# A change to a kernel

A Trainium2 kernel in raw Bass for eight cores. Each change is traced through the code before it is run; then its result is given, and at the end why.

## The inputs

From the reference program:

~~~python
kernel_name = 'mk_sandwich_d1_jaxref_4096_2bb5d5'
def setup_inputs(seed: int = 0):
    np.random.seed(seed)
    _w = jnp.asarray
    def _L0_attn_setup():
        import jax, jax.numpy as jnp
        import numpy as np
        B, S, HID = (1, 2048, 4096)
        H, HK, D = (32, 8, 128)
        L = D // 4
        key = jax.random.key(seed)
        ks = jax.random.split(key, 7)
        s = 0.02
        return {'hidden_states': jax.random.normal(ks[0], (B, S, HID), jnp.float32), 'Wq': jax.random.normal(ks[1], (H * D, HID), jnp.float32) * s, 'Wk_down': jax.random.normal(ks[2], (HK * L, HID), jnp.float32) * s, 'Wv_down': jax.random.normal(ks[3], (HK * L, HID), jnp.float32) * s, 'Wk_up': jax.random.normal(ks[4], (HK * D, HK * L), jnp.float32) * s, 'Wv_up': jax.random.normal(ks[5], (HK * D, HK * L), jnp.float32) * s, 'Wo': jax.random.normal(ks[6], (HID, H * D), jnp.float32) * s}
    _L0_attn_in = _L0_attn_setup()
    def _L0_ffn_setup():
        import jax, jax.numpy as jnp
        import numpy as np
        R = 16
        NUM_EXPERTS = 8
        TOP_K = 2
        LORA_ALPHA = 32
        SCALING = LORA_ALPHA / R
        key = jax.random.key(seed)
        ks = jax.random.split(key, 6)
        d_in, d_out = (4096, 4096)
        x = jax.random.normal(ks[0], (4, 2048, d_in), dtype=jnp.float32)
        W_base = jax.random.normal(ks[1], (d_out, d_in), dtype=jnp.float32) * 0.02
        b_base = jax.random.normal(ks[2], (d_out,), dtype=jnp.float32) * 0.02
        W_router = jax.random.normal(ks[3], (NUM_EXPERTS, d_in), dtype=jnp.float32) * 0.01
        A = jax.random.normal(ks[4], (NUM_EXPERTS, R, d_in), dtype=jnp.float32) * 0.02
        B = jax.random.normal(ks[5], (NUM_EXPERTS, d_out, R), dtype=jnp.float32) * 0.02
        return {'x': x, 'W_base': W_base, 'b_base': b_base, 'W_router': W_router, 'A': A, 'B': B}
    _L0_ffn_in = _L0_ffn_setup()
    _d = {
        "L0_attn_hidden_states": _L0_attn_in["hidden_states"],
        "L0_attn_Wq": _L0_attn_in["Wq"],
        "L0_attn_Wk_down": _L0_attn_in["Wk_down"],
        "L0_attn_Wv_down": _L0_attn_in["Wv_down"],
        "L0_attn_Wk_up": _L0_attn_in["Wk_up"],
        "L0_attn_Wv_up": _L0_attn_in["Wv_up"],
        "L0_attn_Wo": _L0_attn_in["Wo"],
        "L0_ffn_W_base": _L0_ffn_in["W_base"],
        "L0_ffn_b_base": _L0_ffn_in["b_base"],
        "L0_ffn_W_router": _L0_ffn_in["W_router"],
        "L0_ffn_A": _L0_ffn_in["A"],
        "L0_ffn_B": _L0_ffn_in["B"],
    }
    _x0 = _d["L0_attn_hidden_states"]
    _d["L0_attn_hidden_states"] = jax.random.normal(jax.random.fold_in(jax.random.key(seed), 1), (4, 2048, 4096), dtype=_x0.dtype)
    del _x0
    return _d
~~~

## The kernel

This version passes the check below. Parts that the changes do not touch are left out, as marked.

~~~python
import numpy as np
import ml_dtypes
import concourse.bass as bass
import concourse.mybir as mybir
from concourse.bass_utils import run_bass_kernel_spmd
from contextlib import ExitStack
F32 = mybir.dt.float32
BF16 = mybir.dt.bfloat16
I32 = mybir.dt.int32
AF = mybir.ActivationFunctionType
ALU = mybir.AluOpType
AX = mybir.AxisListType
AP = bass.AP
NPBF = ml_dtypes.bfloat16
D = 4096
S = 2048
HK, H, DH = 8, 32, 128
EPS = 1e-5
ISQ = float(1.0 / np.sqrt(128.0))
NSLOT = 12
KV0, KVS, KVC = 4096, 4112, 37120
class Sem:
    def __init__(self, handle):
        self.h, self.n = handle, 0
class Queue:
    def __init__(self, sem):
        self.sem, self.jobs, self.passed = sem, [], {}
    def _waits(self, tokens):
        need = {}
        for tok in tokens:
            if tok is not None and self.passed.get(tok[0], 0) < tok[1]:
                self.passed[tok[0]] = tok[1]
                need[tok[0]] = tok[1]
        return list(need.items())
    def do(self, fn, *after, tell=True):
        waits = self._waits(after)
        if tell:
            self.sem.n += 1
        self.jobs.append((waits, fn, (self.sem, 1) if tell else None))
        return (self.sem, self.sem.n) if tell else None
    def dma(self, fn, sem, *after):
        waits = self._waits(after)
        sem.n += 16
        self.jobs.append((waits, fn, (sem, 16)))
        return (sem, sem.n)
    def wait(self, *after):
        self.jobs.append((self._waits(after), None, None))
    def emit(self, eng):
        for waits, fn, sig in self.jobs:
            for sem, val in waits:
                eng.wait_ge(sem.h, val)
            if fn is not None:
                ins = fn(eng)
                if sig is not None:
                    ins.then_inc(sig[0].h, sig[1])
# ... lines 56 to 68 left out
class Program:
    def __init__(self):
# ... lines 71 to 73 left out
        ext = lambda n, s, d=F32, k="ExternalInput": nc.dram_tensor(n, s, d, kind=k).ap()
# ... lines 75 to 85 left out
        self.msk_h = ext("cst_mask", [128, 256], BF16)
        self.out_h = ext("out", [1024, D], F32, "ExternalOutput")
        base = 16512
        X, K, W, M = base, base + 65536, base + 139776, base + 188928
# ... lines 90 to 92 left out
        self.AU = at("AU", 32768, BF16, X)
        self.FU = at("FU", 32768, BF16, X)
        self.XT = at("XT", 32768, BF16, K)
        self.WKU = at("WKU", 4096, BF16, K)
# ... lines 97 to 100 left out
        self.WRA = at("WRA", 4352, BF16, K + 65536)
        self.XK = at("XK", 4096, BF16, K + 65536)
        self.RING = at("RING", 2048 * NSLOT, BF16, W)
        self.LAT = at("LAT", 8192, BF16, W + 8 * 4096)
# ... lines 105 to 128 left out
        self.PP = [self.stack.enter_context(nc.psum_tensor(f"ps{i}", [128, 1024], F32)) for i in range(4)]
        sem = lambda n: Sem(self.stack.enter_context(nc.semaphore(n)))
        self.PE, self.ACT, self.DVE, self.POOL, self.SP = (
            Queue(sem(n)) for n in ("s_pe", "s_act", "s_dve", "s_pool", "s_sp"))
        self.ring_sem = [sem(f"s_ring{i}") for i in range(NSLOT)]
# ... lines 134 to 137 left out
        self.xq_sem = [sem(f"s_own{i}") for i in range(8)]
        self.out_sem = [sem(f"s_out{i}") for i in range(7)]
        self.unit = 0
        self.landed = []
        self.free = {b: () for b in range(8)}
    def bk(self, b, off=0, n=512, rows=128):
        return self.PP[b // 2][0:rows, 512 * (b % 2) + off:512 * (b % 2) + off + n]
    def st(self, c, n=1):
        return self.ST[:, c:c + n]
    def next_unit(self, *after):
        n = self.unit
        if n >= 192:
            return
        self.unit += 1
        src = (self.wq_h, self.wo_h, self.wb_h)[n // 64][n % 64]
        slot = n % NSLOT
        self.landed.append(self.POOL.dma(
            lambda e: e.dma_start(out=self.RING[:, 2048 * slot:2048 * (slot + 1)], in_=src),
            self.ring_sem[slot], *after))
    def rsqrt_steps(self, v, y, t, n, *after):
        DVE = self.DVE
        V, Y, T = self.st(v, n), self.st(y, n), self.st(t, n)
        a = DVE.do(lambda e: e.tensor_scalar(out=V, in0=V, scalar1=EPS, scalar2=None, op0=ALU.add), *after)
        a = DVE.do(lambda e: e.tensor_scalar(out=Y.bitcast(I32), in0=V.bitcast(I32), scalar1=-0.5,
                                             scalar2=float(0x5F3759DF), op0=ALU.mult, op1=ALU.add), a)
        for _ in range(2):
            a = DVE.do(lambda e: e.tensor_tensor(out=T, in0=Y, in1=Y, op=ALU.mult), a)
            a = DVE.do(lambda e: e.tensor_tensor(out=T, in0=T, in1=V, op=ALU.mult), a)
            a = DVE.do(lambda e: e.tensor_scalar(out=T, in0=T, scalar1=-0.5, scalar2=1.5, op0=ALU.mult, op1=ALU.add), a)
            a = DVE.do(lambda e: e.tensor_tensor(out=Y, in0=Y, in1=T, op=ALU.mult), a)
        return a
    def consts(self):
        DVE = self.DVE
        self.ones = DVE.do(lambda e: e.memset(self.ONE[:], 1.0))
        self.ones_f = DVE.do(lambda e: e.memset(self.ONF[:], 1.0))
        DVE.do(lambda e: e.memset(self.st(0), EPS))
        self.eps = DVE.do(lambda e: e.memset(self.st(1), 1.0))
        clear = DVE.do(lambda e: e.memset(self.st(8, 4), 0.0))
        for i in range(4):
            self.masks = DVE.do(lambda e, i=i: e.memset(self.ST[32 * i:32 * i + 32, 8 + i:9 + i], 1.0 / 32), clear)
    def phase_a(self):
        PE, ACT, DVE, POOL, SP = self.PE, self.ACT, self.DVE, self.POOL, self.SP
        wkv_tok, x_tok, issued, piece = [], {}, [], {}
        def pace():
            return issued[-8] if len(issued) >= 8 else None
        def load_wkv(q):
            wkv_tok.append(POOL.dma(
                lambda e: e.dma_start(out=self.RING[:, 2048 * q:2048 * (q + 1)], in_=self.wkv_h[q]),
                self.ring_sem[q], pace()))
            issued.append(wkv_tok[-1])
        def x_place(s, q):
            t = self.XO if s < 2 else self.XT
            return t, 16384 * (s % 2) + 2048 * q
        def load_x(s, q):
            t, off = x_place(s, q)
            if (s, q) == (0, 7):
                for i in range(4):
                    piece[i] = POOL.dma(lambda e, i=i: e.dma_start(out=t[:, off + 512 * i:off + 512 * (i + 1)],
                                                                   in_=self.xt_h[7][:, 512 * i:512 * (i + 1)]),
                                        self.piece_sem[i], pace() if i == 0 else None)
                x_tok[s, q] = piece[3]
                issued.append(piece[3])
                return
            x_tok[s, q] = POOL.dma(lambda e: e.dma_start(out=t[:, off:off + 2048], in_=self.xt_h[8 * s + q]),
                                   self.x_sem[8 * s + q], pace())
            issued.append(x_tok[s, q])
# ... lines 204 to 207 left out
        def square(s, q):
            t, off = x_place(s, q)
            n = 8 * s + q
            half = 2048 * (n % 2)
            sq_tok[n] = ACT.do(lambda e: e.activation(out=self.SQ[:, half:half + 2048], in_=t[:, off:off + 2048],
                                                      func=AF.Square), x_tok[s, q], sq_used.get(n - 2),
                                *(piece.values() if n == 7 else ()))
        def kv_unit(s, q):
            t, off = x_place(s, q)
            order = ([(i, fc) for fc in range(4) for i in range(4)] if q == 0
                     else [(i, fc) for i in range(4) for fc in range(4)])
            for n, (i, fc) in enumerate(order):
                tok = PE.do(lambda e, i=i, fc=fc: e.matmul(
                    out=self.bk(fc), lhsT=self.RING[:, 2048 * q + 512 * i + 128 * fc:2048 * q + 512 * i + 128 * fc + 128],
                    rhs=t[:, off + 512 * i:off + 512 * (i + 1)], start=(q == 0 and i == 0), stop=(q == 7 and i == 3)),
                    wkv_tok[q], piece[i] if (s, q) == (0, 7) else x_tok[s, q], *(self.free[fc] if q == 0 and i == 0 else ()), tell=(n == 15))
            kv_tok[s, q] = tok
        def strip(b, i):
            return self.PP[b // 2][32 * i:32 * i + 32, 512 * (b % 2):512 * (b % 2) + 512]
        def sum_unit(s, q):
            t, off = x_place(s, q)
            b = 4 + 2 * (s % 2)
            for i in range(4):
                tok = PE.do(lambda e, i=i: e.matmul(out=strip(b, i), lhsT=self.ONE[:, 0:32],
                                                    rhs=t[:, off + 512 * i:off + 512 * (i + 1)], start=(q == 0), stop=(q == 7)),
                            self.ones, *(self.free[b] if q == 0 else ()), tell=(i == 3 and q == 7))
            return tok
        def sq_unit(s, q):
            b = 5 + 2 * (s % 2)
            n = 8 * s + q
            half = 2048 * (n % 2)
            for i in range(4):
                tok = PE.do(lambda e, i=i: e.matmul(out=strip(b, i), lhsT=self.ONE[:, 0:32],
                                                    rhs=self.SQ[:, half + 512 * i:half + 512 * (i + 1)],
                                                    start=(q == 0), stop=(q == 7)),
                            sq_tok[n], *(self.free[b] if q == 0 else ()), tell=(i == 3))
            sq_used[n] = tok
            return tok
        def colsum(q):
            for fc in range(4):
                for i in range(4):
                    col = 2048 * q + 512 * i + 128 * fc
                    tok = PE.do(lambda e, fc=fc, i=i, col=col: e.matmul(
                        out=self.bk(7, fc, 1), lhsT=self.RING[:, col:col + 128], rhs=self.ONE[:, 0:1],
                        start=(q == 0 and fc == 0 and i == 0), stop=(q == 7 and i == 3), skip_group_check=True),
                        self.ones, tell=(q == 7 and fc == 3 and i == 3))
            if q == 7:
                self.negcs = DVE.do(lambda e: e.tensor_scalar(out=self.st(4, 4), in0=self.bk(7, 0, 4), scalar1=-1.0,
                                                              scalar2=None, op0=ALU.mult), tok)
                self.free[7] = (self.negcs,)
        lat_done = []
        self.centred = self.mean_used = None
        raw, summed, spread = {}, {}, {}
        def hand_over(s, sum_tok, sq_tok_):
            b = 4 + 2 * (s % 2)
            used = spread.get(s - 1)
            def latents(*fcs):
                for fc in fcs:
                    raw[s, fc] = ACT.do(lambda e, fc=fc: e.activation(out=self.TMP[:, 512 * fc:512 * (fc + 1)], in_=self.bk(fc),
                                                                      func=AF.Copy), kv_tok[s, 7], lat_done[-1] if lat_done else None)
                    self.free[fc] = (raw[s, fc],)
            def strips(k, tok):
                summed[s, k] = ACT.do(lambda e: e.activation(out=self.SUM[:, 512 * k:512 * (k + 1)], in_=self.bk(b + k),
                                                             func=AF.Copy), tok, used)
# ... lines 272 to 275 left out
        def spread_sums(s):
            b = 4 + 2 * (s % 2)
            for k in range(2):
                tok = PE.do(lambda e, k=k: e.matmul(out=self.bk(b + k), lhsT=self.ONF[:], rhs=self.SUM[:, 512 * k:512 * (k + 1)],
                                                    start=True, stop=True), summed[s, k], self.ones_f, tell=(k == 1))
            spread[s] = tok
        def group_end(s):
# ... lines 283 to 286 left out
            mean = DVE.do(lambda e: e.tensor_scalar(out=self.MEAN[:], in0=self.bk(b), scalar1=1.0 / (32 * D), scalar2=None,
                                                    op0=ALU.mult), spread[s], busy, self.centred, self.mean_used)
            msq = DVE.do(lambda e: e.tensor_tensor(out=rs, in0=self.MEAN[:], in1=self.MEAN[:], op=ALU.mult), mean)
            var = DVE.do(lambda e: e.scalar_tensor_tensor(out=rs, in0=self.bk(b + 1), scalar=1.0 / (32 * D), in1=rs,
                                                          op0=ALU.mult, op1=ALU.subtract), msq)
            self.free[b], self.free[b + 1] = (mean,), (var,)
            tmp = []
            for fc in range(4):
                tmp.append(DVE.do(lambda e, fc=fc: e.scalar_tensor_tensor(
                    out=self.TMP[:, 512 * fc:512 * (fc + 1)], in0=self.MEAN[:], scalar=self.st(4 + fc),
                    in1=self.TMP[:, 512 * fc:512 * (fc + 1)], op0=ALU.mult, op1=ALU.add), mean, self.negcs, raw[s, fc]))
            self.mean_tok = mean
            return own, rs, mean, var, tmp
        def group_out(s, own, rs, mean, var, tmp):
            std = ACT.do(lambda e: e.activation(out=rs, in_=rs, func=AF.Sqrt, bias=self.st(0)), var, self.eps)
            rstd = DVE.do(lambda e: e.reciprocal(out=rs, in_=rs), std)
            for fc in range(4):
                for hp in range(2):
                    for jp in range(2):
                        rs_t, rs_off = (self.RSTD, 512 * s) if own else (self.RSO, 0)
                        row = 1024 if own else 512
                        lat = DVE.do(lambda e, fc=fc, hp=hp, jp=jp, rs_t=rs_t, rs_off=rs_off, row=row: e.tensor_tensor(
                            out=AP(self.LAT, 64 * jp * 8192 + (2 * fc + hp) * 1024 + 64 * s, [[8192, 64], [256, 4], [1, 64]]),
                            in0=AP(self.TMP, 64 * hp * 2048 + 512 * fc + jp, [[2048, 64], [2, 4], [8, 64]]),
                            in1=AP(rs_t, 64 * hp * row + rs_off + jp, [[row, 64], [2, 4], [8, 64]]),
                            op=ALU.mult), rstd, tmp[fc])
            lat_done.append(lat)
            if own:
# ... lines 315 to 321 left out
        def own_means(s):
            b = 4 + 2 * (s % 2)
            for k in range(4):
                tok = PE.do(lambda e, k=k: e.matmul(out=self.bk(b, k, 1), lhsT=self.MEAN[0:1, 128 * k:128 * (k + 1)],
                                                    rhs=self.ST[0:1, 1:2], start=True, stop=True),
                            self.mean_tok, self.eps, *self.free[b], tell=(k == 3))
            self.mean_used = tok
            DVE.do(lambda e: e.tensor_copy(out=self.st(144 + 4 * s, 4), in_=self.bk(b, 0, 4)), tok)
            neg = DVE.do(lambda e: e.tensor_scalar(out=self.st(64 + 4 * s, 4), in0=self.bk(b, 0, 4), scalar1=-1.0,
                                                   scalar2=None, op0=ALU.mult), tok)
            self.free[b] = (neg,)
        for s in range(4):
# ... lines 334 to 355 left out
            if s == 2:
                SP.dma(lambda e: e.dma_start(out=self.ID[:], in_=self.id_h[:]), self.cst_sem, tok)
                self.cst = SP.dma(lambda e: e.dma_start(out=self.MSK[:], in_=self.msk_h[:]), self.cst_sem)
            if s == 2:
                for k in range(2):
                    self.wku_tok = POOL.dma(lambda e, k=k: e.dma_start(out=self.WKU[:, 2048 * k:2048 * (k + 1)],
                                                                       in_=self.wku_h[k]), self.wku_sem, tok)
        def last_group():
            spread_sums(3)
            group_out(3, *group_end(3))
            ACT.do(lambda e: e.activation(out=self.st(23), in_=self.st(0), func=AF.Exp), self.eps)
            self.lat = lat_done[-1]
        self.last_group = last_group
    def q_mm(self, h, n, banks):
# ... lines 370 to 372 left out
        tok = self.PE.do(lambda e: e.matmul(out=self.bk(banks[half]), lhsT=self.RING[:, col:col + 128],
                                            rhs=self.XO[:, 16384 * half + 512 * ic:16384 * half + 512 * (ic + 1)],
                                            start=(ic == 0), stop=(ic == 31)),
                         self.landed[u], self.centred, *(self.free[banks[half]] if ic == 0 else ()),
                         tell=(ic == 31 or n == 47))
# ... lines 378 to 382 left out
        if ic == 31:
            sl = 1024 * (h % 3) + 512 * half
            ev = self.DVE.do(lambda e: e.tensor_tensor(
                out=self.QT[:, sl:sl + 512], in0=self.bk(banks[half]), in1=self.RSTD[:, 512 * half:512 * (half + 1)],
                op=ALU.mult), tok, self.lat, self.rstd_own, self.q_used.get(h - 3))
            self.free[banks[half]] = (ev,)
            self.q_ev[h, half] = ev
    def sq_place(self, slot):
        return (self.QSQ if slot < 2 else self.QSK)[:, 512 * (slot % 2):512 * (slot % 2) + 512]
    def square(self, slot, src, *after):
        self.sq_tok[slot] = self.ACT.do(lambda e: e.activation(out=self.sq_place(slot), in_=src, func=AF.Square),
                                        self.qsq_used[slot], self.lat, *after)
    def norms(self, n, b):
        PE, DVE = self.PE, self.DVE
        ps, off = self.PP[b // 2], 512 * (b % 2)
        for i in range(n):
            tok = PE.do(lambda e, i=i: e.matmul(out=ps[32 * i:32 * i + 32, off:off + 512], lhsT=self.ONE[:, 0:32],
# ... lines 400 to 405 left out
        self.free[b] = (got,)
        self.diag = DVE.do(lambda e: e.tensor_tensor(out=self.ST[:, 12:14].bitcast(BF16), in0=AP(self.ST, 22, [[208, 128], [0, 4]]),
                                                     in1=self.st(8, 4), op=ALU.mult), got, self.masks, self.diag_used)
    def largest(self, b, q_col, k_col=None):
        PE, DVE = self.PE, self.DVE
        tok = self.diag_used = PE.do(lambda e: e.matmul(out=self.bk(b, 0, 4), lhsT=self.ONE[:], rhs=self.ST[:, 12:14].bitcast(BF16),
                                                        start=True, stop=True), self.diag, *self.free[b])
        got = DVE.do(lambda e: e.reduce_max(out=self.st(q_col), in_=self.bk(b, 0, 2), axis=AX.X), tok, self.bound_done)
        if k_col is not None:
            got = DVE.do(lambda e: e.reduce_max(out=self.st(k_col), in_=self.bk(b, 2, 2), axis=AX.X), tok, self.kmax)
        self.free[b] = (got,)
        return got
    def key_max(self, g, tok):
        self.kmax = self.DVE.do(lambda e: e.tensor_tensor(out=self.st(20 + g % 2), in0=self.st(14), in1=self.st(15), op=ALU.max), tok)
    def bound(self, h, q_col, tok):
        b = 24 + h % 3
        a = self.DVE.do(lambda e: e.tensor_tensor(out=self.st(28), in0=self.st(q_col), in1=self.st(20 + (h // 4) % 2), op=ALU.mult),
                        tok, self.kmax, self.bound_done)
        a = self.DVE.do(lambda e: e.tensor_scalar(out=self.ST[:, 29:30].bitcast(I32), in0=self.ST[:, 28:29].bitcast(I32),
                                                  scalar1=0.5, scalar2=float(0x1FBD1DF5), op0=ALU.mult, op1=ALU.add), a)
        self.bound_tok[h] = self.bound_done = self.DVE.do(lambda e: e.tensor_scalar(
            out=self.st(b), in0=self.st(29), scalar1=-1.05 * ISQ, scalar2=None, op0=ALU.mult), a,
            self.exp_tok.get(20 * (h - 3) + 19))
    def q_src(self, h, half):
        off = 1024 * (h % 3) + 512 * half
        return self.QT[:, off:off + 512]
    def k_src(self, g, r):
        off = KV0 + KVS * g + 512 * r
        return self.KV[:, off:off + 512]
    def up(self):
        PE, ACT, DVE = self.PE, self.ACT, self.DVE
# ... lines 437 to 441 left out
        def evict(dst, b, tok):
            q = (ACT, DVE)[count[0] % 2]
            if q is ACT:
                done = ACT.do(lambda e: e.activation(out=dst, in_=b, func=AF.Copy), tok)
            else:
                done = DVE.do(lambda e: e.tensor_copy(out=dst, in_=b), tok)
            return done
        def key_tile(g, pr):
            b = banks[count[0] % 4]
            for jj in range(2):
                tok = PE.do(lambda e, jj=jj: e.matmul(
                    out=self.bk(b), lhsT=self.WKU[:, 1024 * jj + 128 * g:1024 * jj + 128 * (g + 1)],
                    rhs=AP(self.LAT, 2048 * pr + 256 * jj, [[8192, 128], [1024, 2], [1, 256]]),
                    start=(jj == 0), stop=(jj == 1)), self.lat, self.wku_tok, *self.free[b], tell=(jj == 1))
            self.k_tok[g, pr] = evict(self.k_src(g, pr), self.bk(b), tok)
            self.free[b] = (self.k_tok[g, pr],)
            count[0] += 1
        def value_tile(kc, vh):
# ... lines 460 to 467 left out
            self.v_tok[kc, vh] = evict(AP(self.KV, KV0 + KVS * 4 * vh + 2048 + 129 * kc, [[KVC, 128], [KVS, 4], [1, 128]]),
                                       AP(self.PP[b // 2], 512 * (b % 2), [[1024, 128], [128, 4], [1, 128]]), tok)
            self.free[b] = (self.v_tok[kc, vh],)
            count[0] += 1
# ... lines 472 to 475 left out
        for kc in range(16):
            n, r = kc // 4, kc % 4
            if n < 2 and r < 2:
                self.square(r, self.q_src(n, r), self.q_ev[n, r])
            elif n < 2:
                self.square(r, self.k_src(0, 2 * n + r - 2), self.k_tok[0, 2 * n + r - 2])
            for vh in range(2):
# ... lines 483 to 495 left out
    PVB = (2, 2, 2, 3, 3, 3, 6, 6)
    PVO = (0, 129, 258, 0, 129, 258, 0, 129)
    def phase_b(self):
        PE, ACT, DVE = self.PE, self.ACT, self.DVE
# ... lines 500 to 510 left out
        NU = len(units)
# ... lines 512 to 528 left out
        def soft(J):
# ... lines 530 to 533 left out
            self.exp_tok[J] = ACT.do(lambda e: e.activation(
                out=self.PRB[:, pb:pb + tot], in_=self.bk(J % 2, 0, tot), func=AF.Exp, bias=self.st(24 + h % 3), scale=ISQ),
                s_tok[J], self.bound_tok[h], pv_tok.get(J - 4))
            mask_tok[J] = self.exp_tok[J]
            if pieces[0][5]:
                n, ab = pieces[0][3], pieces[0][1]
                if len(pieces) == 1:
                    mask_tok[J] = DVE.do(lambda e: e.tensor_tensor(
                        out=self.PRB[:, pb:pb + 128], in0=self.PRB[:, pb:pb + 128],
                        in1=self.MSK[:, 128 * ab:128 * (ab + 1)], op=ALU.mult), self.exp_tok[J], self.cst)
                else:
                    mask_tok[J] = DVE.do(lambda e: e.tensor_tensor(
                        out=AP(self.PRB, pb, [[2048, 128], [n, 2], [1, 128]]), in0=AP(self.PRB, pb, [[2048, 128], [n, 2], [1, 128]]),
                        in1=AP(self.MSK, 0, [[256, 128], [128, 2], [1, 128]]), op=ALU.mult), self.exp_tok[J], self.cst)
        def values(J):
            h, u = divmod(J, NU)
# ... lines 550 to 562 left out
        def normalise(h, n, tok):
            b, b0, nb = ((2, 0, 3), (3, 3, 3), (6, 6, 2))[n]
            ps, po = self.PP[b // 2], 512 * (b % 2)
            r = DVE.do(lambda e: e.reciprocal(out=self.st(180 + b0, nb), in_=AP(ps, po + 128, [[1024, 128], [129, nb]])),
                       tok, on_tok.get((h - 1, n)))
            on_tok[h, n] = DVE.do(lambda e: e.tensor_tensor(
                out=AP(self.ON, 128 * b0, [[1024, 128], [128, nb], [1, 128]]),
                in0=AP(ps, po, [[1024, 128], [129, nb], [1, 128]]),
                in1=AP(self.ST, 180 + b0, [[208, 128], [1, nb], [0, 128]]), op=ALU.mult), r, turned.get((h - 1, n)))
            self.free[b] = (on_tok[h, n],)
        def turn(h, n):
            b0, nb = ((0, 3), (3, 3), (6, 2))[n]
            for k in range(nb):
                c = 128 * (b0 + k)
                tok = PE.do(lambda e, k=k, c=c: e.matmul(out=self.bk(7, 128 * k, 128), lhsT=self.ON[:, c:c + 128], rhs=self.ID[:],
                                                         start=True, stop=True),
                            on_tok[h, n], self.cst, *self.free[7], tell=(k == nb - 1))
            turned[h, n] = tok
            c = 1024 * h + 128 * b0
            at_tok[h, n] = DVE.do(lambda e: e.tensor_copy(out=self.AT[:, c:c + 128 * nb], in_=self.bk(7, 0, 128 * nb)), tok)
            self.free[7] = (at_tok[h, n],)
# ... lines 584 to 630 left out
        self.free[0], self.free[1] = (self.exp_tok[32 * NU - 2],), (self.exp_tok[32 * NU - 1],)
    TB = [4, 5, 0, 1, 2, 3, 6, 7]
    def load_xq(self, k, *after):
        t, c = divmod(k, 4)
        dst = self.xq_place(t, c)
        self.xq_tok[k] = self.SP.dma(lambda e: e.dma_start(out=dst, in_=self.xq_h[128 * t:128 * (t + 1), 1024 * c:1024 * (c + 1)]),
                                     self.xq_sem[k % 8], *after)
    def xq_place(self, t, c):
        return (self.STG if t % 2 else self.XQR)[:, 1024 * c:1024 * (c + 1)]
    def dense(self, t, u, og, A, n0, b, *after, tell=False, start, stop):
        n = n0 + 8 * og + u
        off = 2048 * (n % NSLOT)
        def four(e):
            for c in range(4):
                a = 1024 * (4 * u + c) + 128 * t
                ins = e.matmul(out=self.bk(b), lhsT=A[:, a:a + 128], rhs=self.RING[:, off + 512 * c:off + 512 * (c + 1)],
                               start=(start and c == 0), stop=(stop and c == 3))
            return ins
        return self.PE.do(four, self.landed[n], *after, *(self.free[b] if start else ()), tell=tell)
    def early(self, n, at_tok):
        u, t, c = n // 8, n // 4 % 2, n % 4
        a = 1024 * (4 * u + c) + 128 * t
        off = 2048 * ((64 + u) % NSLOT) + 512 * c
        b = self.TB[t]
        self.PE.do(lambda e: e.matmul(out=self.bk(b), lhsT=self.AT[:, a:a + 128], rhs=self.RING[:, off:off + 512],
                                      start=(u == 0 and c == 0), stop=False),
                   self.landed[64 + u], at_tok[4 * u + c, 2], *(self.free[b] if u == 0 and c == 0 else ()), tell=False)
    def phase_c(self):
        PE, ACT, DVE, SP, POOL = self.PE, self.ACT, self.DVE, self.SP, self.POOL
        self.xq_tok = {}
        for k in range(4):
            self.wra_tok = POOL.dma(lambda e, k=k: e.dma_start(out=self.WRA[:, 1088 * k:1088 * (k + 1)],
                                                               in_=self.wra_h[:, 1088 * k:1088 * (k + 1)]),
                                    self.wra_sem, self.pv_end)
        self.load_bt(0, self.pv_end)
        bn = {}
        def evict(t, og, b, tok):
            off = 4096 * t + 512 * og
            ev = ACT.do(lambda e: e.activation(out=self.AU[:, off:off + 512], in_=self.bk(b), func=AF.Copy), tok)
            self.free[b] = (ev,)
            c = 48 * t + 6 * og
            bn[t, og] = DVE.do(lambda e: e.bn_stats(out=self.BN[:, c:c + 6], in_=self.AU[:, off:off + 512]), ev)
        for og in range(7):
            for u in range(8):
                for t in range(2 if og == 0 and u < 7 else 0, 8):
# ... lines 676 to 679 left out
                    if t == 7 and og == 6 and u >= 4:
                        self.load_xq(u - 4, tok)
                    elif t == 7:
                        self.next_unit(tok)
                    if og == 0 and u == 0 and t in (3, 4):
                        self.turn(31, t - 2)
                        if t == 4:
                            for k in range(4, 8):
                                self.load_xq(k, self.turned[31, 2])
        self.sqs_end = None
        self.turned_tok, self.x2_ready, self.added = {}, {}, {}
        squared, cen = {}, {}
        def stats(t):
            a = DVE.do(lambda e: e.bn_aggr(out=self.st(32 + 2 * t, 2), in_=self.BN[:, 48 * t:48 * (t + 1)]), bn[t, 7])
            cen[t] = ACT.do(lambda e: e.activation(out=self.st(80 + t), in_=self.st(33 + 2 * t), func=AF.Sqrt, bias=self.st(0)), a)
        def centre(t):
            r = DVE.do(lambda e: e.reciprocal(out=self.st(48 + t), in_=self.st(80 + t)), cen[t])
            m = DVE.do(lambda e: e.tensor_tensor(out=self.st(56 + t), in0=self.st(32 + 2 * t), in1=self.st(48 + t), op=ALU.mult), r)
            c = DVE.do(lambda e: e.tensor_tensor(out=self.st(72 + t), in0=self.st(64 + t), in1=self.st(56 + t), op=ALU.subtract), m)
            cen[t] = DVE.do(lambda e: e.tensor_scalar(
                out=self.AU[:, 4096 * t:4096 * (t + 1)], in0=self.AU[:, 4096 * t:4096 * (t + 1)], scalar1=self.st(48 + t),
                scalar2=self.st(72 + t), op0=ALU.mult, op1=ALU.add), c, bn[t, 7])
        def add(t, k):
            off, n = 4096 * t + 1024 * k, 4 * t + k
            x = self.added[t, k] = DVE.do(lambda e: e.tensor_tensor(
                out=self.AU[:, off:off + 1024], in0=self.AU[:, off:off + 1024], in1=self.xq_place(t, k), op=ALU.add),
                cen[t], self.xq_tok[n])
            if t < 6:
                self.load_xq(n + 8, x)
            elif t == 6:
                self.next_unit(x)
        def squares(t, *ks):
            for k in ks:
                off, n = 4096 * t + 1024 * k, 4 * t + k
                squared[t] = self.sqs_end = ACT.do(lambda e, off=off, n=n: e.activation(
                    out=self.SQS[:], in_=self.AU[:, off:off + 1024], func=AF.Square, accum_out=self.st(112 + n)),
                    self.added[t, k], self.pv_end, self.sqs_end)
        def rstd(t0):
            a = DVE.do(lambda e: e.reduce_sum(out=self.st(152 + t0, 4), in_=AP(self.ST, 112 + 4 * t0, [[208, 128], [4, 4], [1, 4]]),
                                              axis=AX.X), squared[t0 + 3])
            a = DVE.do(lambda e: e.tensor_scalar(out=self.st(152 + t0, 4), in0=self.st(152 + t0, 4), scalar1=1.0 / D,
                                                 scalar2=None, op0=ALU.mult), a)
            self.r2_tok[t0] = self.rsqrt_steps(152 + t0, 160 + t0, 168 + t0, 4, a)
        def turn(t, f, pair):
            b = 2 * pair
            def eight(e):
                for k in range(8):
                    off = 4096 * t + 128 * (8 * f + k)
                    ins = e.matmul(out=self.PP[pair][:, 128 * k:128 * (k + 1)], lhsT=self.AU[:, off:off + 128], rhs=self.ID[:],
                                   start=True, stop=True)
                return ins
            tok = PE.do(eight, self.added[t, f], *self.free[b], *self.free[b + 1])
            dst = AP(self.X3T, 8192 * f + 128 * t, [[32768, 128], [1024, 8], [1, 128]])
            src = AP(self.PP[pair], 0, [[1024, 128], [128, 8], [1, 128]])
            if t == 7:
                got = DVE.do(lambda e: e.tensor_copy(out=dst, in_=src), tok)
            else:
                got = ACT.do(lambda e: e.activation(out=dst, in_=src, func=AF.Copy), tok)
            self.free[b] = self.free[b + 1] = (got,)
            self.turned_tok[t, f] = got
        self.turn2, self.squares = turn, squares
        owed = []
        for t in range(8):
            for u in range(8):
                tok = self.dense(t, u, 7, self.AT, 64, 4 + t % 4, start=(u == 0), stop=(u == 7), tell=(u == 7 or t == 7))
                if t == 7:
                    owed.append(tok)
                if t >= 1:
                    if u == 0:
                        stats(t - 1)
                        if t >= 2:
                            add(t - 2, 3)
                        centre(t - 1)
                    elif u in (1, 2, 3):
                        add(t - 1, u - 1)
                if t >= 2 and u % 2 == 1:
                    turn(t - 2, u // 2, u // 2 % 2)
                if t >= 3 and u in (3, 5):
                    squares(t - 3, u // 2 - 1)
            evict(t, 7, 4 + t % 4, tok)
        stats(7)
        add(6, 3)
        centre(7)
        for k in range(4):
            add(7, k)
        for tok in owed:
            self.next_unit(tok)
        self.rstd = rstd
    def load_bt(self, og, *after):
        b = 1024 * (og % 2)
        sem = self.bt_sem[og % 2]
        self.POOL.dma(lambda e: e.dma_start(out=self.BT[:, b:b + 512], in_=self.bt_h[:, 512 * og:512 * (og + 1)]), sem, *after)
        self.bt_tok[og] = self.POOL.dma(lambda e: e.dma_start(out=self.BT[:, b + 512:b + 1024],
                                                              in_=AP(self.bb_h.tensor, 512 * og, [[0, 128], [1, 512]])), sem, *after)
    TD = [4, 5, 6, 7, 0, 1, 2, 3]
    def phase_d(self):
        PE, ACT, DVE, SP, POOL = self.PE, self.ACT, self.DVE, self.SP, self.POOL
        routed, hw_ready, hwt = {}, {}, {}
        bn, loraed = {}, {}
        place = lambda t, b0: (b0 + t % 4 // 2, 136 * (t % 2))
        def router(t, b0):
            b, off = place(t, b0)
            def mms(e):
                for ic in range(32):
                    ins = e.matmul(out=self.bk(b, off, 136), lhsT=self.X3T[:, 1024 * ic + 128 * t:1024 * ic + 128 * (t + 1)],
                                   rhs=self.WRA[:, 136 * ic:136 * (ic + 1)], start=(ic == 0), stop=(ic == 31))
                return ins
            routed[t] = self.router_end = PE.do(mms, *(self.turned_tok[t, f] for f in range(4)), self.wra_tok, *self.free[b])
        def experts(t0, b0):
            L = 32 * t0
            lg, mx, ex, cw = (AP(self.SML, L + 32 * k, [[256, 128], [8, 4], [1, 8]]) for k in range(4))
            top = lambda n: AP(self.SML, L + 32 + n, [[256, 128], [8, 4], [0, 8]])
            for t in range(t0, t0 + 4):
                b, off = place(t, b0)
                a = DVE.do(lambda e, t=t, b=b, off=off: e.tensor_scalar(
                    out=self.SML[:, L + 8 * (t - t0):L + 8 * (t - t0) + 8], in0=self.bk(b, off, 8), scalar1=self.st(160 + t),
                    scalar2=None, op0=ALU.mult), routed[t0 + 3], self.r2_tok[t0], self.added[7, 3])
            for t in range(t0, t0 + 4):
                m = DVE.do(lambda e, t=t: e.max(out=self.SML[:, L + 32 + 8 * (t - t0):L + 40 + 8 * (t - t0)],
                                                in_=self.SML[:, L + 8 * (t - t0):L + 8 * (t - t0) + 8]), a)
            d = DVE.do(lambda e: e.tensor_tensor(out=ex, in0=lg, in1=top(0), op=ALU.subtract), m)
            x = ACT.do(lambda e: e.activation(out=ex, in_=ex, func=AF.Exp), d)
            g = DVE.do(lambda e: e.tensor_tensor(out=cw, in0=lg, in1=top(1), op=ALU.is_ge), m)
            c = DVE.do(lambda e: e.tensor_tensor(out=cw, in0=cw, in1=ex, op=ALU.mult), g, x)
            a = DVE.do(lambda e: e.reduce_sum(out=self.st(176 + t0, 4), in_=cw, axis=AX.X), c)
            a = DVE.do(lambda e: e.reciprocal(out=self.st(184 + t0, 4), in_=self.st(176 + t0, 4)), a)
            a = DVE.do(lambda e: e.scalar_tensor_tensor(out=cw, in0=cw, scalar=2.0, in1=AP(self.ST, 184 + t0, [[208, 128], [1, 4], [0, 8]]),
                                                        op0=ALU.mult, op1=ALU.mult), a)
            for t in range(t0, t0 + 4):
                b, off = place(t, b0)
                hw_ready[t] = DVE.do(lambda e, t=t, b=b, off=off: e.tensor_tensor(
                    out=AP(self.HWR, 128 * (t % 4), [[512, 128], [16, 8], [1, 16]]),
                    in0=AP(self.PP[b // 2], 512 * (b % 2) + off + 8, [[1024, 128], [16, 8], [1, 16]]),
                    in1=AP(self.SML, L + 96 + 8 * (t - t0), [[256, 128], [1, 8], [0, 16]]), op=ALU.mult), a, hwt.get(0))
            self.free[b0] = self.free[b0 + 1] = (hw_ready[t0 + 3],)
        def hw_turn(t0, b):
            for t in range(t0, t0 + 4):
                tok = PE.do(lambda e, t=t: e.matmul(out=self.bk(b, 128 * (t - t0), 128), lhsT=self.HWR[:, 128 * (t % 4):128 * (t % 4 + 1)],
                                                    rhs=self.ID[:], start=True, stop=True), hw_ready[t0 + 3], *self.free[b])
            hwt[t0] = ACT.do(lambda e: e.activation(out=self.HWT[:, 128 * t0:128 * (t0 + 4)], in_=self.bk(b), func=AF.Copy), tok)
            self.free[b] = (hwt[t0],)
        def lora_evict(t, og, b=None):
            b = self.TD[t] if b is None else b
            bt = 1024 * (og % 2)
            tok = PE.do(lambda e: e.matmul(out=self.bk(b), lhsT=self.HWT[:, 128 * t:128 * (t + 1)],
                                           rhs=self.BT[:, bt:bt + 512], start=False, stop=True), hwt[4 * (t // 4)], self.bt_tok[og])
            off, c = 4096 * t + 512 * og, 48 * t + 6 * og
            ev = DVE.do(lambda e: e.scalar_tensor_tensor(
                out=self.FU[:, off:off + 512], in0=self.bk(b), scalar=self.st(160 + t), in1=self.BT[:, bt + 512:bt + 1024],
                op0=ALU.mult, op1=ALU.add), tok, self.bt_tok[og], self.r2_tok[4 * (t // 4)], self.kept if (t, og) == (7, 0) else None)
            self.free[b] = (ev,)
            bn[t, og] = DVE.do(lambda e: e.bn_stats(out=self.BN[:, c:c + 6], in_=self.FU[:, off:off + 512]), ev)
            loraed[og] = ev
        def block(t, u, og, tell=False):
            return self.dense(t, u, og, self.X3T, 128, self.TD[t], *(self.turned_tok[t, f] for f in range(4)),
                              start=(u == 0), stop=False, tell=tell)
        for t in range(4):
            router(t, 2)
            self.turn2(6, t, 0)
        fills = {3: (7, 0), 6: (7, 1), 9: (7, 2), 12: (7, 3)}
        for n in range(32):
            block(n % 4, n // 4, 0)
            if n in fills:
                self.turn2(fills[n][0], fills[n][1], 0)
            if n in (0, 2, 4, 6):
                self.squares(n // 2, 2, 3)
            if n == 8:
                self.squares(4, 2, 3)
            if n in (13, 18):
                self.squares(5 + (n == 18), 0, 1, 2, 3)
            if n == 12:
                self.rstd(0)
            if n == 24:
                experts(0, 2)
        hw_turn(0, 2)
        self.squares(7, 0, 1, 2, 3)
        self.load_bt(1, self.sqs_end)
        for u in range(8):
            for t in range(4, 8):
                tok = block(t, u, 0, tell=(t == 7))
            self.next_unit(tok)
            if u == 0:
                for t in range(4):
                    lora_evict(t, 0)
                self.rstd(4)
            if u == 2:
                for t in range(4, 8):
                    router(t, 4)
                experts(4, 4)
                self.kept = DVE.do(lambda e: e.tensor_copy(out=self.XK[:], in_=self.AU[:, 4096 * 7:4096 * 8]),
                                   self.router_end, *(self.added[7, k] for k in range(4)))
            if u == 6:
                hw_turn(4, 4)
        for t in range(4, 8):
            lora_evict(t, 0)
        self.load_bt(2, loraed[0])
        add_tok = {}
        for og in range(1, 7):
            for u in range(8):
                for t in range(8):
                    tok = block(t, u, og, tell=(t == 7))
                    if u == 7:
                        lora_evict(t, og)
                self.next_unit(tok)
            if og + 2 < 8:
                self.load_bt(og + 2, loraed[og])
        spare = tok
        out_tok = {}
        y_tok = {}
        def stage(n):
            k = n % 7
            return self.STG[:, 1024 * k:1024 * (k + 1)] if k < 3 else self.OUT[:, 1024 * (k - 3):1024 * (k - 2)]
        def stats(t):
            a = DVE.do(lambda e: e.bn_aggr(out=self.st(32 + 2 * t, 2), in_=self.BN[:, 48 * t:48 * (t + 1)]), bn[t, 7])
            return ACT.do(lambda e: e.activation(out=self.st(80 + t), in_=self.st(33 + 2 * t), func=AF.Sqrt, bias=self.st(0)), a)
        def shift(t, std):
            r = DVE.do(lambda e: e.reciprocal(out=self.st(48 + t), in_=self.st(80 + t)), std)
            m = DVE.do(lambda e: e.tensor_tensor(out=self.st(56 + t), in0=self.st(32 + 2 * t), in1=self.st(48 + t), op=ALU.mult), r)
            c = DVE.do(lambda e: e.tensor_tensor(out=self.st(72 + t), in0=self.st(144 + t), in1=self.st(56 + t), op=ALU.subtract), m)
            if t == 7:
                for k in (1, 2, 3):
                    off = 4096 * t + 1024 * k
                    y_tok[t, k] = ACT.do(lambda e, off=off: e.activation(
                        out=self.FU[:, off:off + 1024], in_=self.FU[:, off:off + 1024], func=AF.Identity,
                        bias=self.st(72 + t), scale=self.st(48 + t)), c, bn[t, 7])
                off = 4096 * t
                y_tok[t, 0] = DVE.do(lambda e: e.tensor_scalar(
                    out=self.FU[:, off:off + 1024], in0=self.FU[:, off:off + 1024], scalar1=self.st(48 + t),
                    scalar2=self.st(72 + t), op0=ALU.mult, op1=ALU.add), c, bn[t, 7])
                return
            for hf in range(2):
                off = 4096 * t + 2048 * hf
                y_tok[t, 2 * hf] = y_tok[t, 2 * hf + 1] = ACT.do(lambda e, off=off: e.activation(
                    out=self.FU[:, off:off + 2048], in_=self.FU[:, off:off + 2048], func=AF.Identity,
                    bias=self.st(72 + t), scale=self.st(48 + t)), c, bn[t, 7])
        PAIRS = (0, 1, 3)
        def back(t, k):
            pair = PAIRS[(4 * t + k) % 3]
            b = 2 * pair
            def eight(e):
                for j in range(8):
                    c = 1024 * (8 * k + j) + 128 * t
                    ins = e.matmul(out=self.PP[pair][:, 128 * j:128 * (j + 1)], lhsT=self.X3T[:, c:c + 128], rhs=self.ID[:],
                                   start=True, stop=True)
                return ins
            return pair, PE.do(eight, *self.free[b], *self.free[b + 1])
        def add(t, k):
            n = 4 * t + k
            off, to = 4096 * t + 1024 * k, stage(n)
            if t == 7:
                add_tok[t, k] = DVE.do(lambda e: e.tensor_tensor(
                    out=to, in0=self.FU[:, off:off + 1024], in1=self.XK[:, 1024 * k:1024 * (k + 1)], op=ALU.add),
                    y_tok[t, k], self.kept, out_tok.get(n - 7), spare)
            else:
                pair, tok = back(t, k)
                add_tok[t, k] = DVE.do(lambda e: e.tensor_tensor(
                    out=to, in0=self.FU[:, off:off + 1024], in1=self.PP[pair][:], op=ALU.add),
                    y_tok[t, k], tok, out_tok.get(n - 7), spare)
                self.free[2 * pair] = self.free[2 * pair + 1] = (add_tok[t, k],)
            out_tok[n] = SP.dma(lambda e: e.dma_start(out=self.out_h[128 * t:128 * (t + 1), 1024 * k:1024 * (k + 1)], in_=to),
                                self.out_sem[n % 7], add_tok[t, k])
        for t in range(8):
            b = 4 + t % 2
            for u in range(8):
                self.dense(t, u, 7, self.X3T, 128, b, start=(u == 0), stop=False)
                if u == 1 and t >= 2:
                    add(t - 2, 2)
                if u == 1 and t >= 1:
                    shift(t - 1, std)
                if u == 2 and t >= 2:
                    add(t - 2, 3)
                if t == 7 and u >= 4:
                    add(6, u - 4)
                elif t >= 1 and u in (4, 6):
                    add(t - 1, u // 2 - 2)
            lora_evict(t, 7, b)
            std = stats(t)
        shift(7, std)
        for k in range(4):
            add(7, k)
        SP.wait(*(out_tok[n] for n in range(25, 32)))
    def build(self):
        self.bt_tok, self.r2_tok = {}, {}
        self.consts()
        self.phase_a()
        self.phase_b()
        self.phase_c()
        self.phase_d()
        with self.nc.Block() as block:
            block.tensor(self.PE.emit)
            block.scalar(self.ACT.emit)
            block.vector(self.DVE.emit)
            block.gpsimd(self.POOL.emit)
            block.sync(self.SP.emit)
        self.stack.close()
        return self.nc
def own_tokens(p):
    return np.concatenate([np.arange(128) + 128 * (2 * i + p) for i in range(8)])
def lay_weights(inputs):
    f32 = np.float32
    c = np.ascontiguousarray
    get = lambda n: np.asarray(inputs[n], f32)
    g = {}
    wk = get("L0_attn_Wk_down").reshape(8, 32, D)
    wv = get("L0_attn_Wv_down").reshape(8, 32, D)
    wkv = np.concatenate([wk, wv], axis=1).reshape(512, D)
    g["wkv"] = c(wkv.T.reshape(8, 4, 128, 512).transpose(0, 2, 1, 3)).reshape(8, 128, 2048)
    ku = get("L0_attn_Wk_up").T.reshape(2, 128, 1024).transpose(1, 0, 2).reshape(128, 2048)
    vu = get("L0_attn_Wv_up").T.reshape(2, 128, 1024).transpose(1, 0, 2).reshape(128, 2048)
    g["wkuv"] = c(np.stack([ku, vu]))
    wq = get("L0_attn_Wq").reshape(32, 128, 2, 16, 128)
    g["wq"] = c(wq.transpose(0, 2, 4, 3, 1)).reshape(64, 128, 2048)
    for name, key in (("wo", "L0_attn_Wo"), ("wb", "L0_ffn_W_base")):
        wo = get(key).reshape(8, 512, 8, 4, 128)
        g[name] = c(wo.transpose(0, 2, 4, 3, 1)).reshape(64, 128, 2048)
    ra = np.concatenate([get("L0_ffn_W_router"), get("L0_ffn_A").reshape(128, D)], axis=0)
    g["wra"] = c(ra.reshape(136, 32, 128).transpose(2, 1, 0)).reshape(128, 32 * 136)
    g["bt"] = c(get("L0_ffn_B").transpose(0, 2, 1).reshape(128, D))
    g["bb"] = c(get("L0_ffn_b_base"))
    g["cst_ident"] = np.eye(128, dtype=NPBF)
    return g
def make_mask(p):
    c = np.arange(128)
    q = 128 * p + np.arange(128)
    out = []
    for par in (p, 1 - p):
        row = 32 * (c // 16) + 16 * par + c % 16
        out.append((row[:, None] <= q[None, :]).astype(NPBF))
    return np.concatenate(out, axis=1)
def make_in_maps(inputs):
    x = np.asarray(inputs["L0_attn_hidden_states"], np.float32)
    g = lay_weights(inputs)
    maps = []
    for core in range(8):
        b, p = core // 2, core % 2
        m = dict(g)
        own, other = own_tokens(p), own_tokens(1 - p)
        xs = x[b][np.concatenate([own, other])]
        m["xt"] = np.ascontiguousarray(
            xs.reshape(4, 512, 8, 4, 128).transpose(0, 2, 4, 3, 1)).reshape(32, 128, 2048)
        m["xq"] = np.ascontiguousarray(xs[:1024])
        m["cst_mask"] = make_mask(p)
        maps.append(m)
    return maps
def kernel(**inputs):
    in_maps = make_in_maps(inputs)
    nc = Program().build()
    res = run_bass_kernel_spmd(nc, in_maps, core_ids=list(range(8)))
    out = np.empty((4, S, D), np.float32)
    for core in range(8):
        b, p = core // 2, core % 2
        out[b, own_tokens(p)] = res.results[core]["out"]
    return out
~~~

## The check

Each version is built for the chip and then run in the instruction-level simulator with its race detector on. The run must end, and the outputs must be finite and agree with the reference within bounds. A version can fail by a data race, a semaphore race, a deadlock, NaN or inf, wrong values, a read of memory that it has not written, or a refusal by the build. The simulator fills memory that was never written with NaN and refuses most reads of bytes that still belong to an earlier tile. The race detector takes semaphore waits and drains, with what follows from them, as order. Queue order serves between TensorE's matmuls and transposes, except in the row-tile case below; on another engine it does not order a compute instruction's write after an earlier compute instruction's read, whatever the distance. It also counts as data races, when nothing orders them, two engines on one PSUM bank and 32-partition quadrant, reads included; two matmuls from different row tiles of one tiling mode into one bank and quadrant; and two Pool instructions in which different Q7 cores both read or both write the same 16 partitions, the cores being counted from each operand's start partition. A wait on an engine's compute instruction covers its earlier compute instructions. Most reads of SBUF or PSUM bytes last written under another tensor's name are refused, padding included.

## Change 1, to the kernel above

~~~diff
--- before.py
+++ after.py
@@ -834,8 +834,8 @@
             return self.dense(t, u, og, self.X3T, 128, self.TD[t], *(self.turned_tok[t, f] for f in range(4)),
                               start=(u == 0), stop=False, tell=tell)
         for t in range(4):
+            self.turn2(6, t, 0)
             router(t, 2)
-            self.turn2(6, t, 0)
         fills = {3: (7, 0), 6: (7, 1), 9: (7, 2), 12: (7, 3)}
         for n in range(32):
             block(n % 4, n // 4, 0)
@@ -897,15 +897,17 @@
             m = DVE.do(lambda e: e.tensor_tensor(out=self.st(56 + t), in0=self.st(32 + 2 * t), in1=self.st(48 + t), op=ALU.mult), r)
             c = DVE.do(lambda e: e.tensor_tensor(out=self.st(72 + t), in0=self.st(144 + t), in1=self.st(56 + t), op=ALU.subtract), m)
             if t == 7:
-                for k in (1, 2, 3):
+                for k in (2, 3):
                     off = 4096 * t + 1024 * k
                     y_tok[t, k] = ACT.do(lambda e, off=off: e.activation(
                         out=self.FU[:, off:off + 1024], in_=self.FU[:, off:off + 1024], func=AF.Identity,
                         bias=self.st(72 + t), scale=self.st(48 + t)), c, bn[t, 7])
-                off = 4096 * t
-                y_tok[t, 0] = DVE.do(lambda e: e.tensor_scalar(
-                    out=self.FU[:, off:off + 1024], in0=self.FU[:, off:off + 1024], scalar1=self.st(48 + t),
-                    scalar2=self.st(72 + t), op0=ALU.mult, op1=ALU.add), c, bn[t, 7])
+                for k in (0, 1):
+                    off = 4096 * t + 1024 * k
+                    y_tok[t, k] = DVE.do(lambda e, off=off: e.tensor_scalar(
+                        out=self.FU[:, off:off + 1024], in0=self.FU[:, off:off + 1024], scalar1=self.st(48 + t),
+                        scalar2=self.st(72 + t), op0=ALU.mult, op1=ALU.add), c, bn[t, 7])
+                    add(t, k)
                 return
             for hf in range(2):
                 off = 4096 * t + 2048 * hf
@@ -927,15 +929,20 @@
             n = 4 * t + k
             off, to = 4096 * t + 1024 * k, stage(n)
             if t == 7:
-                add_tok[t, k] = DVE.do(lambda e: e.tensor_tensor(
-                    out=to, in0=self.FU[:, off:off + 1024], in1=self.XK[:, 1024 * k:1024 * (k + 1)], op=ALU.add),
-                    y_tok[t, k], self.kept, out_tok.get(n - 7), spare)
-            else:
-                pair, tok = back(t, k)
-                add_tok[t, k] = DVE.do(lambda e: e.tensor_tensor(
-                    out=to, in0=self.FU[:, off:off + 1024], in1=self.PP[pair][:], op=ALU.add),
-                    y_tok[t, k], tok, out_tok.get(n - 7), spare)
-                self.free[2 * pair] = self.free[2 * pair + 1] = (add_tok[t, k],)
+                for m in ((0, 512), (512, 1024)) if k == 3 else ((0, 1024),):
+                    add_tok[t, k] = DVE.do(lambda e, m=m: e.tensor_tensor(
+                        out=to[:, m[0]:m[1]], in0=self.FU[:, off + m[0]:off + m[1]],
+                        in1=self.XK[:, 1024 * k + m[0]:1024 * k + m[1]], op=ALU.add),
+                        y_tok[t, k], self.kept, out_tok.get(n - 7), spare)
+                    out_tok[n] = SP.dma(lambda e, m=m: e.dma_start(
+                        out=self.out_h[128 * t:128 * (t + 1), 1024 * k + m[0]:1024 * k + m[1]], in_=to[:, m[0]:m[1]]),
+                        self.out_sem[n % 7], add_tok[t, k])
+                return
+            pair, tok = back(t, k)
+            add_tok[t, k] = DVE.do(lambda e: e.tensor_tensor(
+                out=to, in0=self.FU[:, off:off + 1024], in1=self.PP[pair][:], op=ALU.add),
+                y_tok[t, k], tok, out_tok.get(n - 7), spare)
+            self.free[2 * pair] = self.free[2 * pair + 1] = (add_tok[t, k],)
             out_tok[n] = SP.dma(lambda e: e.dma_start(out=self.out_h[128 * t:128 * (t + 1), 1024 * k:1024 * (k + 1)], in_=to),
                                 self.out_sem[n % 7], add_tok[t, k])
         for t in range(8):
@@ -948,14 +955,15 @@
                     shift(t - 1, std)
                 if u == 2 and t >= 2:
                     add(t - 2, 3)
-                if t == 7 and u >= 4:
-                    add(6, u - 4)
+                if t == 7 and u >= 5:
+                    add(6, u - 5)
                 elif t >= 1 and u in (4, 6):
                     add(t - 1, u // 2 - 2)
             lora_evict(t, 7, b)
             std = stats(t)
+        add(6, 3)
         shift(7, std)
-        for k in range(4):
+        for k in (2, 3):
             add(7, k)
         SP.wait(*(out_tok[n] for n in range(25, 32)))
     def build(self):
~~~

### Trace

1. The diff, hunk by hunk.
 - Hunk 1: `self.turn2(6, t, 0)` moves ahead of `router(t, 2)`. Touches PP[0] (banks 0 and 1), router banks 2 and 3, X3T, AU and WRA.
 - Hunk 2: in `shift(7, ...)`, ACT scales FU columns k = 2, 3 only. DVE scales k = 0, 1, each followed by `add(t, k)`. Touches FU, ST, STG, XK.
 - Hunk 3: in `add` for t == 7, k == 3 is split into halves [0, 512) and [512, 1024), each with its own DMA on `out_sem[n % 7]`. The other tiles take the flattened path with the same calls.
 - Hunk 4: the t == 7 adds of tile 6 move from `u >= 4` with index `u - 4` to `u >= 5` with index `u - 5`. `add(6, 3)` comes after the loop, and the last loop is `for k in (2, 3)`. Touches OUT/STG stages, PP[0], PP[1], PP[3], out_sem and out_h.

2. Hunk 1, order on PE. For t = 0, `turn(6, 0, 0)` waits `self.added[6, 0]` and `free[0]`, `free[1]`. `added[6, 0]` is a DVE instruction queued in phase_c, and its inputs `cen[6]` and `xq_tok[24]` do not depend on any router. The last of these, `added[6, 3]`, is queued after `stats(7)`, which needs `bn[7, 7]` from the evict of tile 7. PE has already queued those matmuls. Is there a cycle? None: nothing in that chain waits on router output.

3. Hunk 1, data. The turn writes banks 0 and 1, and ACT copies them to X3T at 8192*f + 128*6. The router for t = 0..3 reads X3T at 1024*ic + 128*t, so tile 6 columns are disjoint from it. The router writes bank 2 (t = 0, 1) or 3 (t = 2, 3), which no pair-0 turn uses. `*self.free[b]` for banks 2 and 3 still holds the ACT copy of `turn(5, 3, 1)`, since the pair-0 turns change only free[0] and free[1]. `router(t)` keeps its own waits on `self.turned_tok[t, f]` and `self.wra_tok`. The swap is sound.

4. Hunk 2, names. `shift` now calls `add`, defined further down in phase_d. The first call of `shift` is in the loop after both definitions, so the closure resolves. `off` is bound as a default in both lambdas.

5. Hunk 2, order. DVE `tensor_scalar` on FU[28672:29696] waits `c, bn[t, 7]`. Token c follows m, which follows r, so st(55) and st(79) are written. `bn[7, 7]` is a lower DVE value covered by c. `add(7, 0)` then waits `y_tok[7, 0]`. ACT works on k = 2, 3 at disjoint columns. No gap appears here; all operands are SBUF operands on DVE or ACT.

6. Hunk 3, tile 7 staging. n = 28, 29, 30, 31 give stages 0, 1, 2, 3. Each add waits `out_tok.get(n - 7)`, that is 21, 22, 23, 24. For n = 31 both halves write OUT[0:512] and OUT[512:1024]. The first half waits `out_tok[24]`; the second relies on the recorded passed value on the same DVE queue. Their DMAs read disjoint halves and write disjoint columns of out_h.

7. Hunk 3, semaphore. Can a wait on `out_sem[3]` be met by the wrong increments? The two n = 31 DMAs both raise it, and the only later wait is `SP.wait(...)` with `out_tok[31]`, the full total. The wait for `out_tok[24]` precedes the add that gates the first n = 31 DMA, so no increment of 31 can meet it. The skill's DMA page warns about two in-flight DMAs on one semaphore with an intermediate wait; none lies between these two. This is clean.

8. Hunk 4, branches by hand. The code is `if t == 7 and u >= 5: add(6, u - 5)` and `elif t >= 1 and u in (4, 6): add(t - 1, u // 2 - 2)`. For t = 3: u = 4 gives add(2, 0), u = 6 gives add(2, 1), as before. For t = 7:
 - u = 1: add(5, 2), shift(6). u = 2: add(5, 3).
 - u = 4: the first test is now false, and the elif is true, so add(6, 0).
 - u = 5: add(6, 0).
 - u = 6: the first test holds, so add(6, 1).
 - u = 7: add(6, 2).
 - After the loop: add(6, 3).
 So `add(6, 0)` runs twice. Formerly u = 4 took the first branch, so it ran once.

9. Does the repeat collide? Both calls have n = 24, stage 24 % 7 = 3, so `to` is OUT[:, 0:1024]. The first call queues the DVE write and then a DMA with `in_=to` to out_h[768:896, 0:1024] on out_sem[3], after its add token. The second call runs `back(6, 0)` with PAIRS[0] = 0, and PE waits `free[0]`, `free[1]`, which is the first DVE add. PSUM is therefore ordered. The DVE add then waits `y_tok[6, 0]`, `tok`, `out_tok.get(n - 7)` and `spare`. With n - 7 = 17, the token is for the third user of out_sem[3] (n = 3, 10, 17, value 48). The first n = 24 DMA completes at 64, and nothing in the second add names 64.

10. Could another wait order it? Between the two adds DVE has no other instruction: u = 4 to u = 5 queues only one dense unit on PE and the second `back`. Dense waits on weights that landed, and PE never waits on out_sem. SP issues the second DMA after the second add's token only. So the DVE write of OUT[:, 0:1024] is unordered with the first DMA's read of the same bytes.

11. The destination collides as well. Two DMAs write out_h[768:896, 0:1024], both issued by SP with no wait on out_sem[3] between them. The skill's DMA page states that two DMAs on one engine or queue are not ordered and that the completion semaphore is the ordering available. Values would agree, since FU and X3T are unchanged and both adds compute the same sum, so wrong numbers are not expected.

12. Remaining effects of the repeat. `out_tok[24]` becomes value 80, and n = 31 ends at 112; the final wait asks for the total. `add_tok[6, 0]` refills free[0] and free[1], and add(6, 3), with index 27 % 3 = 0, waits on them. No deadlock follows.

13. Weighing. Hunks 1 to 3 close on their waits. Hunk 4 leaves u = 4 to the elif and issues tile 6, column block 0 twice, with an unguarded overwrite of a staging buffer under an outgoing DMA and two unordered writes of one DRAM region. It holds on every schedule because no wait exists. The forecast is a data race reported at the second `add(6, 0)`.

Verdict before the run: it fails with a data race (chance of passing: 3 in 100).

### Result

The version failed with a data race.

~~~text
RaceCondition: Single-core race (core 0)
WRITE(OUT_65) without proper synchronization with prior op READ(OUT_65) that updates s_out3 to 64, but this WRITE only waited on s_out3 >= 48. The prior op is SDMA packets on HWDGE queue of SP (qSPDynamicHW) engines 0,1,2,3,4,5,6,7,8,9,10,11,12,13,14,15 (#58 on engine 0).
Prior Instruction I-18753 :  SP DMACopy out=[dt.float32@out_set+3145728:[[4096, 128], [1, 1024]]] in=[dt.float32@OUT_65_set:[[4096, 128], [1, 1024]]] queue=qSPDynamicHW mode=Copy oob_is_err=True cce_op=AluOpType.bypass single_packet=False ant_dge_precooked=True  update:S[s_out3]+=16
Current Instruction I-18105 : DVE TensorTensor out=[dt.float32@OUT_65_set:[[4096, 128], [1, 1024]]] in=[dt.bfloat16@FU_45_set+24576:[[32768, 128], [1, 1024]], dt.float32@ps0_set:[[1024, 128], [1, 1024]]] op=AluOpType.add  update:S[s_dve]++1
~~~

## Trying a fix

Steps 8 to 10 found it: the write that waited on `s_out3 >= 48` is the repeated `add(6, 0)`, and the read raising it to 64 is the first call's DMA to `out_set+3145728`, row 768. A repair must keep tile 7 out of the `elif`.

~~~diff
--- before.py
+++ after.py
@@ -958,5 +958,5 @@
                 if t == 7 and u >= 5:
                     add(6, u - 5)
-                elif t >= 1 and u in (4, 6):
+                elif 1 <= t < 7 and u in (4, 6):
                     add(t - 1, u // 2 - 2)
             lora_evict(t, 7, b)
~~~

At t = 7, u = 4 now queues no add, so blocks 0 to 3 of tile 6 are each added once, at u = 5, 6, 7 and after the loop. `out_sem[3]` stands at 64 after n = 24 and at 96 after both halves of n = 31, which the last wait names in full. Tiles 1 to 6 keep their branch. The remaining risk is a fault in hunks 1 to 3 that the race hid; their waits appear to close, so it weighs little. Chance of passing: 93 in 100.

The patched version passed the check.

The pass confirms that the branch test was the fault; the patched version was not run on a chip. The patch cures it by issuing each block of tile 6 once, and gives up no part of the change. "A repair must keep tile 7 out of the `elif`" is too strong: the `elif` could issue `add(6, 0)` if the first branch used `u - 4` and the `add(6, 3)` after the loop were dropped. No run tested hunks 1 to 3 alone.

## Why change 1 failed

The deciding rule is the check's: semaphore waits and drains, with what follows from them, are order, and a DVE write needs such order after a DMA's read of the same bytes. The read by the first `add(6, 0)`'s DMA raises `s_out3` to 64, and DVE had waited only for 48 when the second `add(6, 0)` wrote `OUT[:, 0:1024]` again. Before the change, `if t == 7 and u >= 4` kept t = 7 out of the elif for both u = 4 and u = 6, so each block was added once and its staging slot had one user per wait.

On a chip the rewrite should be harmless: FU, X3T and ID are unchanged between the calls, so both adds and both DMAs carry identical bytes. This follows from the code and is not run.

The trace in hindsight. The forecast was right. Step 8 decided it by running t = 7 trip by trip, and step 9 gave the wait that falls short, with the same two counts as the message. The result settles the question of step 10: no other wait orders the pair. It does not show the output overlap of step 11, which the repair removes as well. That step's remark that wrong numbers are not expected agrees with the code. The patched version's pass supports steps 2 to 7: with hunk 4 mended, the other edits raised no fault in the simulator.

To carry over. When a threshold in an if/elif chain inside an issue loop is moved, run the trips it releases through the later branches and check that each (tile, block) is issued exactly once. Where the wait is keyed to the block, as `out_tok.get(n - 7)` is, a repeated issue reuses its staging slot with a wait that covers only the user before the first issue.
